# A change to a kernel

A Trainium2 kernel in raw Bass. Each change is traced through the code before it is run; then its result is given, and at the end why.

## The inputs

From the reference program:

~~~python
kernel_name = 'mk_adaln_attn_ffn_d2_seqx_r4_dc7b98'
~~~

The reference program's inputs, by name, type and shape:

~~~text
x: float32 [2, 1024, 256]
condB_tauraws: float32 [2]
cond_256: float32 [2, 64]
condB_bn2: float32 [2]
cond_1024: float32 [2, 256]
itok_B_0_2: int32 [2]
condB_zX: float32 [2]
condB_zY: float32 [2]
condB_zR: float32 [2]
itok_B_0_7: int32 [2]
L0_cond_tau_ctx: float32 []
L0_cond_Wg: float32 [256, 512]
L0_cond_bg: float32 [256]
L0_cond_Wn1: float32 [64, 256]
L0_cond_bn1: float32 [64]
L0_cond_Wsoma: float32 [256, 256]
L0_cond_bsoma: float32 [256]
L0_cond_Wtemp: float32 [256, 256]
L0_cond_btemp: float32 [256]
L0_cond_Wout: float32 [256, 256]
L0_cond_gamma: float32 [256]
L0_cond_beta: float32 [256]
L0_attn_ln1_w: float32 [256]
L0_attn_ln1_b: float32 [256]
L0_attn_in_proj_w: float32 [1160, 256]
L0_attn_conv_w: float32 [640, 4]
L0_attn_conv_b: float32 [640]
L0_attn_dt_bias: float32 [8]
L0_attn_A_log: float32 [8]
L0_attn_D: float32 [8]
L0_attn_norm_w: float32 [512]
L0_attn_out_proj_w: float32 [256, 512]
L0_attn_ln2_w: float32 [256]
L0_attn_ln2_b: float32 [256]
L0_attn_mlp_w1: float32 [1024, 256]
L0_attn_mlp_b1: float32 [1024]
L0_attn_mlp_w2: float32 [256, 1024]
L0_attn_mlp_b2: float32 [256]
L0_cond2_W1: float32 [256, 64]
L0_cond2_b1: float32 [64]
L0_cond2_v: float32 [64]
L0_ffn_keys: float32 [16, 256]
L0_ffn_w1: float32 [16, 1024, 256]
L0_ffn_b1: float32 [16, 1024]
L0_ffn_w2: float32 [16, 256, 1024]
L0_ffn_b2: float32 [16, 256]
L0_ffn_rw: float32 [16, 256]
L0_ffn_rb: float32 [16]
L1_attn_Wq: float32 [256, 256]
L1_attn_Wk: float32 [256, 256]
L1_attn_Wv: float32 [256, 256]
L1_attn_Wo: float32 [256, 256]
L1_attn_lambda_q1: float32 [32]
L1_attn_lambda_k1: float32 [32]
L1_attn_lambda_q2: float32 [32]
L1_attn_lambda_k2: float32 [32]
L1_attn_gamma: float32 [64]
L1_cond2_weight: float32 [8, 256, 256]
L1_cond2_bias: float32 [8, 256]
L1_ffn_wg: float32 [256, 8]
L1_ffn_w1: float32 [8, 256, 1024]
L1_ffn_b1: float32 [8, 1024]
L1_ffn_w2: float32 [8, 1024, 256]
L1_ffn_b2: float32 [8, 256]
~~~

## The kernel

This version passes the check below. Parts that the changes do not touch are left out, as marked.

~~~python
from contextlib import ExitStack
import numpy as np
import concourse.bass as bass
from concourse import mybir
F32 = mybir.dt.float32
I32 = mybir.dt.int32
U32 = mybir.dt.uint32
BF16 = mybir.dt.bfloat16
F32R = mybir.dt.float32r
ALU = mybir.AluOpType
ACT = mybir.ActivationFunctionType
AX = mybir.AxisListType
B, T, E = 2, 1024, 256
N = B * T
P = 128
NT = N // P
TB = T // P
EB = E // P
W = 512
# ... lines 20 to 23 left out
FF = 1024
FB = FF // P
E0, TOPK = 16, 4
# ... lines 27 to 38 left out
def offsets(table):
    at, out = 0, {}
# ... lines 41 to 46 left out
CONST_AT, NCONST = offsets(CONSTS)
def shape_constants():
    c = np.zeros((P, NCONST), np.float32)
    k = np.arange(P)
    def put(name, a):
        at, n = CONST_AT[name]
# ... lines 53 to 76 left out
def cond_phase(nc, k):
    ps, c = k.ps, k.col
    with ExitStack() as ctx:
        def sb(name, shape, dt=F32):
            return ctx.enter_context(nc.sbuf_tensor(name, shape, dt))
# ... lines 82 to 100 left out
        def _(sp):
# ... lines 102 to 112 left out
            sp.dma_start(k.X[:, :, 0:E], k.d["x"].rearrange("(i p) e -> p i e", p=P)).then_inc(k.s_x, 16)
# ... lines 114 to 118 left out
            sp.dma_start(k.b2a[:, :], k.d["b2a"]).then_inc(k.s_wB, 16)
# ... lines 120 to 124 left out
        def _(pe):
# ... lines 126 to 160 left out
            for i in range(NT):
# ... lines 162 to 165 left out
                for j in range(EB):
                    last = nc.tensor.matmul(ps[:, g % 8, h * E:(h + 1) * E], somT[:, j, i * P:(i + 1) * P],
                                            k.wout[:, j, :], start=(h == 0 and j == 0), stop=(j == EB - 1),
                                            skip_group_check=True)
# ... lines 170 to 198 left out
        def _(dve):
            then = chain(k, dve, "dve")
            nc.vector.memset(k.eps[:, :], EPS).then_inc(k.c_init, 1)
            nc.vector.memset(k.X[:, :, E:E + 1], 1.0).then_inc(k.c_init, 1)
# ... lines 203 to 209 left out
            for d in range(2):
                nc.vector.tensor_tensor(bw[:, :, d], bl[:, :, d], tmp[:, 6:8], ALU.subtract).then_inc(k.c_bdiff, 1)
            dve.wait_ge(k.s_wA, 16 * 5)
            for d in range(2):
                nc.vector.tensor_scalar(w2b[:, d, :], k.const("ones")[0:HID], c("wn2", d)[0:HID], None,
                                        ALU.mult).then_inc(k.c_w2b, 1)
# ... lines 216 to 258 left out
            for i in range(NT):
                g, h = OUT + i // 2, i % 2
                nc.vector.tensor_scalar(k.res0[:, i, :], ps[:, g % 8, h * E:(h + 1) * E], mv[:, i, 0:1],
                                        rstd[:, i:i + 1], ALU.subtract, ALU.mult).then_inc(k.c_norm, 1)
# ... lines 263 to 277 left out
            for i in range(NT):
                nc.vector.tensor_scalar(k.hn[:, i, :], k.res0[:, i, :], mv[:, i, 0:1], rstd[:, i:i + 1],
                                        ALU.subtract, ALU.mult).then_inc(k.c_hn, 1)
# ... lines 281 to 291 left out
def chain(k, eng, name):
    sem, count = k.chains[name]
    def then(ins):
        count[0] += 1
        ins.then_inc(sem, 1)
        eng.wait_ge(sem, count[0])
    return then
def transpose_phase(nc, k, src, dst, wname, bname, s, loads=None):
    with nc.Block() as block:
# ... lines 301 to 310 left out
        def evacuate(eng, which):
            for g in range(which, NW * EB, 2):
                w, f = g // EB, g % EB
                eng.wait_ge(s["mm"], g + 1)
# ... lines 315 to 333 left out
def inproj_phase(nc, k):
    ps = k.ps
    with ExitStack() as ctx:
        def sb(name, shape, dt=F32):
            return ctx.enter_context(nc.sbuf_tensor(name, shape, dt))
# ... lines 339 to 344 left out
        def _(pe):
# ... lines 346 to 363 left out
            nc.tensor.matmul(ps[0:DS, DT, P:2 * P], k.const("ones", 0, DS), k.dtA[:, :], start=False, stop=True,
                             skip_group_check=True).then_inc(k.i_cs, 1)
        @block.scalar
        def _(act):
            then = chain(k, act, "act")
            nc.scalar.activation(k.expA[:, :], k.row("alog", 0, NH), ACT.Exp).then_inc(k.i_expA, 1)
            for g in range(CB * NW):
# ... lines 371 to 378 left out
                at = 3 + (w % 2) * W
# ... lines 380 to 431 left out
def ssd_phase(nc, k):
    ps = k.ps
    Z, XT, BC, SEG, YD, YO, S = 0, 1, 2, 3, 5, 6, 7
    with ExitStack() as ctx:
        def sb(name, shape, dt=F32):
            return ctx.enter_context(nc.sbuf_tensor(name, shape, dt))
# ... lines 438 to 461 left out
        def _(pe):
            def prepare(i):
                tok = slice(i * P, (i + 1) * P)
                if i:
                    pe.wait_ge(k.m_xst, i)
                for f in range(4):
                    last = nc.tensor.transpose(ps[:, XT, f * P:(f + 1) * P], k.post[:, f, tok], k.const("ident"))
                last.then_inc(k.m_xt, 1)
                if i:
                    pe.wait_ge(k.m_bcu, 2 * i)
                nc.tensor.transpose(ps[:, BC, 0:DS], k.post[0:DS, 4, tok], k.const("ident", 0, DS)[0:DS, :])
                nc.tensor.matmul(ps[:, BC, P:2 * P], k.post[0:DS, 4, tok], k.CT[:, tok], start=True,
                                 stop=True).then_inc(k.m_bc, 1)
                pe.wait_ge(k.m_G, i + 1)
                if i:
                    pe.wait_ge(k.m_E, i)
                for q in range(NH):
                    last = nc.tensor.matmul(ps[:, SEG + q // 4, (q % 4) * P:(q % 4 + 1) * P], G[:, i % 2, q, :],
                                            k.const("le"), start=(q % 4 == 0), stop=True, skip_group_check=True)
                last.then_inc(k.m_seg, 1)
                if i:
                    pe.wait_ge(k.m_sz, i)
                for j in range(EB):
                    last = nc.tensor.matmul(ps[:, Z, :], k.hT[:, j, tok], k.win[:, j, 0:DI], start=(j == 0),
                                            stop=(j == EB - 1))
                last.then_inc(k.m_z, 1)
            def combine(i):
# ... lines 489 to 493 left out
                for q in range(NH):
                    last = nc.tensor.matmul(ps[:, YD, q * HD:(q + 1) * HD], M[:, i % 2, q, :],
                                            xdt[:, i % 2, q * HD:(q + 1) * HD], start=(q == 0), stop=True,
                                            skip_group_check=True)
# ... lines 498 to 516 left out
        def _(act):
# ... lines 518 to 521 left out
            for i in range(NT):
# ... lines 523 to 526 left out
                nc.scalar.copy(xst[:, i % 2, :], ps[:, XT, :]).then_inc(k.m_xst, 1)
# ... lines 528 to 571 left out
        def _(dve):
            then = chain(k, dve, "dve")
            def prepare(i):
                dve.wait_ge(k.m_bc, i + 1)
                if i >= 2:
                    dve.wait_ge(k.m_S, i - 1 - (i - 1) // TB)
                nc.vector.tensor_copy(Bt[:, i % 2, :], ps[:, BC, 0:DS]).then_inc(k.m_bcu, 1)
                if i:
                    dve.wait_ge(k.m_M, i)
                nc.vector.tensor_tensor(cbm[:, :], ps[:, BC, P:2 * P], k.const("le"), ALU.mult).then_inc(k.m_bcu, 1)
                dve.wait_ge(k.m_bcu, 2 * i + 2)
                dve.wait_ge(k.m_E, i + 1)
                if i >= 2:
                    dve.wait_ge(k.m_yd, i - 1)
                nc.vector.tensor_tensor(M[:, i % 2, :, :], Ex[:, :, :],
                                        cbm[:, :].unsqueeze(1).to_broadcast([P, NH, P]), ALU.mult).then_inc(k.m_M, 1)
                dve.wait_ge(k.m_tz, i + 1)
                nc.vector.scalar_tensor_tensor(sz[:, i % 2, :], sz[:, i % 2, :], 1.0, ps[:, Z, :], ALU.add,
                                               ALU.mult).then_inc(k.m_sz, 1)
# ... lines 591 to 621 left out
def outproj_phase(nc, k):
    ps = k.ps
    with ExitStack() as ctx:
        def sb(name, shape, dt=F32):
            return ctx.enter_context(nc.sbuf_tensor(name, shape, dt))
# ... lines 627 to 630 left out
        TR, OUT = 0, 4
# ... lines 632 to 690 left out
def load_mlp(k):
    def loads(sp):
# ... lines 693 to 695 left out
def mlp_phase(nc, k):
    ps = k.ps
    with ExitStack() as ctx:
        def parts(name, shape):
            return [ctx.enter_context(nc.sbuf_tensor(name + part, shape, F32R)) for part in "hl"]
        w1, w2 = parts("mw1_", [P, EB, FF]), parts("mw2_", [P, FB, E])
        hTp = parts("mhT_", [P, EB, N])
        hidp = parts("mhid_", [P, FB, W])
# ... lines 704 to 733 left out
        def _(act):
            act.wait_ge(k.s_mw, 16)
            nc.scalar.copy(w1[0][:, :, :], k.mw1[:, :, :]).then_inc(k.p_wh, 1)
            act.wait_ge(k.s_mw2, 16)
            nc.scalar.copy(w2[0][:, :, :], k.mw2[:, :, :]).then_inc(k.p_wh, 1)
# ... lines 739 to 745 left out
        def _(pool):
            for n, (parts_, whole) in enumerate(((w1, k.mw1), (w2, k.mw2))):
                pool.wait_ge(k.p_wh, n + 1)
                nc.gpsimd.tensor_tensor(parts_[1][:, :, :], whole[:, :, :], parts_[0][:, :, :],
                                        ALU.subtract).then_inc(k.p_w, 1)
        @block.vector
        def _(dve):
            for w in range(NW):
# ... lines 754 to 757 left out
                nc.vector.tensor_tensor(lo, x, hi, ALU.subtract).then_inc(k.p_in, 1)
            for w in range(NW):
                if w:
                    dve.wait_ge(k.p_down, 4 * w)
                for f in range(FB):
                    g = w * FB + f
                    dve.wait_ge(k.p_act, g + 1)
                    nc.vector.tensor_copy(hidp[0][:, f, :], hid[:, f, :]).then_inc(k.p_hi, 1)
                    dve.wait_ge(k.p_hi, g + 1)
                    nc.vector.tensor_tensor(hidp[1][:, f, :], hid[:, f, :], hidp[0][:, f, :],
                                            ALU.subtract).then_inc(k.p_lo, 1)
# ... lines 769 to 773 left out
def pool_phase(nc, k):
    ps = k.ps
    A, ROW, MISC, UU = 0, 2, 4, 5
    PO = (6, 7, 0, 1)
    with ExitStack() as ctx:
        def sb(name, shape, dt=F32):
            return ctx.enter_context(nc.sbuf_tensor(name, shape, dt))
# ... lines 781 to 789 left out
        it = sb("it", [P, B], I32)
# ... lines 791 to 846 left out
        def _(act):
# ... lines 848 to 852 left out
            for w in range(NW):
                act.wait_ge(k.q_row, w + 1)
                nc.scalar.copy(srow[:, w * W:(w + 1) * W], ps[:, ROW + w % 2, :]).then_inc(k.q_srow, 1)
# ... lines 856 to 864 left out
        def _(dve):
            then = chain(k, dve, "dve")
            nc.vector.tensor_scalar(vb[:, :], k.const("ones")[0:HID], k.col("c2v", 0)[0:HID], None,
                                    ALU.mult).then_inc(k.q_vb, 1)
# ... lines 869 to 884 left out
            for b in range(B):
                dve.wait_ge(k.q_srow, 2 * (b + 1))
                s = srow[:, b * T:(b + 1) * T]
                then(nc.vector.tensor_reduce(mx[:, :], s.rearrange("p (c t) -> p c t", c=TB), AX.X, ALU.max))
                nc.vector.tensor_tensor(ex[:, b, :], scol[:, b * TB:(b + 1) * TB], mx[:, :],
                                        ALU.subtract).then_inc(k.q_ex, 1)
                then(nc.vector.tensor_tensor(mxd[:, :], mx[0:8, :], k.const("ident", 0, 8)[0:8], ALU.mult))
                then(nc.vector.tensor_reduce(mxc[:, b:b + 1], mxd[:, :], AX.X, ALU.add))
                dve.wait_ge(k.q_exp, b + 1)
                nc.vector.tensor_tensor(e8[:, b, :, :], k.const("delta8", 0, 64).rearrange("p (c q) -> p c q", c=8),
# ... lines 895 to 900 left out
                blend(pen[:, :], (k.const("penp"), k.const("pens"), k.const("penc")), b)
                pb = k.const("penb", 0, 24)[0:8].rearrange("p (q c) -> p q c", q=3)
# ... lines 903 to 909 left out
                then(nc.vector.tensor_scalar(srev[:, 0:TB], k.const("cntp", 0, TB), -1.0, T + 1.0, ALU.mult, ALU.add))
                then(nc.vector.tensor_scalar(srev[:, TB:2 * TB], k.const("cntp", 0, TB), 0.0, T - 1.0, ALU.mult,
                                             ALU.add))
                blend(cb, (k.const("cntp", 0, TB), srev[:, 0:TB], srev[:, TB:2 * TB]), b)
# ... lines 914 to 917 left out
                then(nc.vector.tensor_tensor(den[:, i:i + 1], ps[:, PO[i % 4], E:E + 1], cnt[:, i:i + 1], ALU.mult))
                then(nc.vector.reciprocal(den[:, i:i + 1], den[:, i:i + 1]))
                nc.vector.tensor_scalar(pool_rows[:, i, :], ps[:, PO[i % 4], 0:E], den[:, i:i + 1], None,
                                        ALU.mult).then_inc(k.q_out, 1)
JT = dict(sel=0, n=17, base=33, free=49, pairs=66, blk=82)
JOB = 256
# ... lines 924 to 930 stand in the diff
        k2 = sb("k2", [P, EB, E0])
        G = sb("Gr", [P, EB, E0])
        rb = sb("rbk", [P, E0])
        lg = sb("lg", [P, NT, E0])
        v8 = sb("v8", [P, NT, 8])
        i8 = sb("i8", [P, NT, 8], U32)
# ... lines 937 to 941 left out
        a = sb("act", [1, E0, NB])
        rk = sb("rk", [1, E0, NB])
        nj = sb("nj", [1, 6, E0])
        big = sb("big", [1, E0 * NB * NB])
        lst = sb("lst", [1, E0, NB])
        perm = sb("perm", [1, E0, E0])
        jf = sb("jf", [1, JT["blk"] + E0 * NB])
        block = ctx.enter_context(nc.Block())
        @block.tensor
        def _(pe):
            pe.wait_ge(k.r_k2, 1)
            for j in range(EB):
                last = nc.tensor.matmul(ps[:, KK, 0:E0], k.const("ones"), k2[:, j, :], start=(j == 0),
# ... lines 955 to 957 left out
            for i in range(NT):
                for j in range(EB):
                    last = nc.tensor.matmul(ps[:, LG, i * E0:(i + 1) * E0], k.hT[:, j, i * P:(i + 1) * P], G[:, j, :],
                                            start=(i == 0 and j == 0), stop=(j == EB - 1), skip_group_check=True)
            last.then_inc(k.r_lg, 1)
            pe.wait_ge(k.r_wd, 1)
            nc.tensor.matmul(ps[:, CNT, 0:NT * E0], k.const("ones"), k.wE[:, :, :].rearrange("p e i -> p (e i)"),
                             start=True, stop=True).then_inc(k.r_cnt, 1)
            for g in range(NW):
                for t in range(4):
# ... lines 968 to 973 stand in the diff
            nc.scalar.activation(w4[:, :, :], w4[:, :, :], ACT.Exp).then_inc(k.r_exp, 1)
# ... lines 975 to 980 stand in the diff
            load_first_mixture(sp, k, 0, 0)
        @block.gpsimd
        def _(pool):
            for j in range(EB):
                nc.gpsimd.tensor_copy(k.hTh[:, j, :], k.hT[:, j, :]).then_inc(k.r_hi, 1)
            pool.wait_ge(k.r_lg, 1)
            for j in range(EB):
                pool.wait_ge(k.r_hi, j + 1)
                nc.gpsimd.tensor_tensor(k.hTl[:, j, :], k.hT[:, j, :], k.hTh[:, j, :], ALU.subtract)
        @block.vector
        def _(dve):
# ... lines 992 to 996 left out
            then(nc.vector.tensor_tensor(rb[:, :], k.row("rb", 0, E0), ps[:, KK, 0:E0], ALU.subtract))
            dve.wait_ge(k.r_lg, 1)
            then(nc.vector.tensor_tensor(lg[:, :, :], ps[:, LG, 0:NT * E0].rearrange("p (i e) -> p i e", e=E0),
# ... lines 1000 to 1005 left out
            nc.vector.tensor_tensor(w4[:, :, :], v8[:, :, 0:TOPK], v8[:, :, 0:1].to_broadcast([P, NT, TOPK]),
                                    ALU.subtract).then_inc(k.r_v, 1)
# ... lines 1008 to 1010 left out
            then(nc.vector.tensor_reduce(den[:, :], w4[:, :, :], AX.X, ALU.add))
# ... lines 1012 to 1015 left out
            for q in range(TOPK):
                wide = lambda ap: ap.to_broadcast([P, NT, E0])
                then(nc.vector.tensor_tensor(oh[:, :, :], k.const("iota", 0, E0).unsqueeze(1).to_broadcast([P, NT, E0]),
# ... lines 1019 to 1023 left out
            sums = ps[0:1, CNT, 0:NT * E0].rearrange("p (e b t) -> p e b t", e=E0, b=NB)
            then(nc.vector.tensor_reduce(a[:, :, :], sums, AX.X, ALU.add))
            then(nc.vector.tensor_scalar(a[:, :, :], a[:, :, :], 0.0, None, ALU.is_gt))
            then(nc.vector.tensor_reduce(nj[:, 0, :], a[:, :, :], AX.X, ALU.add))
# ... lines 1028 to 1040 left out
            def permute(out, values):
                then(nc.vector.tensor_tensor(pick, pm, values.to_broadcast([1, E0, E0]), ALU.mult))
                then(nc.vector.tensor_reduce(out, pick, AX.X, ALU.add))
            permute(jf[:, JT["sel"]:JT["sel"] + E0], iota.unsqueeze(1))
            then(nc.vector.memset(jf[:, JT["sel"] + E0:JT["n"]], 0.0))
            nc.vector.tensor_copy(k.jobs[:, 0:JT["n"]], jf[:, 0:JT["n"]]).then_inc(k.r_sel, 1)
            permute(jf[:, JT["n"]:JT["n"] + E0], nj[:, 0:1, :])
            then(nc.vector.memset(rk[:, :, 0:1], 0.0))
            for q in range(1, NB):
                then(nc.vector.tensor_tensor(rk[:, :, q:q + 1], rk[:, :, q - 1:q], a[:, :, q - 1:q], ALU.add))
            eq = big[:, 0:E0 * NB * NB].rearrange("p (e r b) -> p e r b", e=E0, r=NB)
            then(nc.vector.tensor_tensor(a[:, :, :], a[:, :, :], iota[:, 0:NB].unsqueeze(1).to_broadcast([1, E0, NB]),
                                         ALU.mult))
            for e in range(E0):
                then(nc.vector.tensor_tensor(eq[:, e], rk[:, e:e + 1, :].to_broadcast([1, NB, NB]),
                                             iota[:, 0:NB].unsqueeze(2).to_broadcast([1, NB, NB]), ALU.is_equal))
                then(nc.vector.tensor_tensor(eq[:, e], eq[:, e], a[:, e:e + 1, :].to_broadcast([1, NB, NB]), ALU.mult))
            then(nc.vector.tensor_reduce(lst[:, :, :], eq, AX.X, ALU.add))
            for q in range(NB):
                permute(jf[:, JT["blk"] + q:JT["blk"] + E0 * NB:NB], lst[:, :, q].unsqueeze(1))
# ... lines 1061 to 1063 left out
            then(nc.vector.tensor_reduce(jf[:, JT["pairs"]:JT["pairs"] + 1], nj[:, 3, 0:E0 // 2], AX.X, ALU.add))
# ... lines 1065 to 1068 left out
            then(nc.vector.tensor_tensor(jb, jb, jn, ALU.subtract))
            then(nc.vector.memset(jf[:, JT["free"]:JT["free"] + 2], 0.0))
            then(nc.vector.tensor_copy(jf[:, JT["free"] + 2:JT["free"] + E0 + 1], jf[:, JT["base"] + 1:JT["base"] + E0]))
            nc.vector.tensor_copy(k.jobs[:, JT["n"]:], jf[:, JT["n"]:])
def product3(nc, out, lhs, rhs, start, stop, **kw):
    for n, (a, b) in enumerate(((0, 0), (0, 1), (1, 0))):
        last = nc.tensor.matmul(out, lhs[a], rhs[b], start=(start and n == 0), stop=(stop and n == 2), **kw)
    return last
def job_entry(eng, k, name, at, limit):
    return eng.value_load(k.jobs[0:1, bass.ds(at + JT[name], 1)], min_val=0, max_val=limit)
def load_first_mixture(sp, k, s, q):
    e = job_entry(sp, k, "sel", s, E0 - 1)
    sp.dma_start(k.w1s[q][:, :, :], k.d["ew1"][bass.ds(e, 1)].squeeze(0)).then_inc(k.s_e[q], 16)
    sp.dma_start(k.w2s[q][:, :, :], k.d["ew2"][bass.ds(e, 1)].squeeze(0)).then_inc(k.s_e[q], 16)
    sp.dma_start(k.b1s[q][:, :], k.d["eb1"][bass.ds(e, 1)].squeeze(0)).then_inc(k.s_e[q], 16)
def experts_phase(nc, k):
    ps = k.ps
# ... lines 1086 to 1118 stand in the diff
        @block.sync
        def _(sp):
            pairs = entry(sp, "pairs", 0, E0 // 2)
# ... lines 1122 to 1151 stand in the diff
                    for j in range(EB):
                        last = product3(nc, ps[:, f // 2, (f % 2) * JOB:(f % 2 + 1) * JOB],
                                        [w[:, j, f * P:(f + 1) * P] for w in w1[q]],
                                        [k.hTh[:, j, tok], k.hTl[:, j, tok]], f % 2 == 0 and j == 0, j == EB - 1,
# ... lines 1156 to 1192 stand in the diff
            dve.sem_inc(k.e_lo, PAIRS)
# ... lines 1194 to 1204 stand in the diff
                    f = slice(2 * g, 2 * g + 2)
                    dve.wait_ge(k.e_act, n * FB + (FB + 2 * g + 2))
                    nc.vector.tensor_copy(hi[:, f, :], hid[:, f, :]).then_inc(k.e_dhi, 1)
                    dve.wait_ge(k.e_dhi, n * PAIRS + (g + 1))
                    nc.vector.tensor_tensor(lo[:, f, :], hid[:, f, :], hi[:, f, :], ALU.subtract).then_inc(k.e_lo, 1)
                for t in range(TILES):
                    dve.wait_ge(k.e_down, n * TILES + (TILES + t + 1))
                    dve.wait_ge(k.e_y, n * TILES + (TILES + t))
# ... lines 1213 to 1225 stand in the diff
        def sb(name, shape, dt=F32):
            return ctx.enter_context(nc.sbuf_tensor(name, shape, dt))
        nb = sb("nb", [P, EB, N])
        du = k.att[:, :, :].rearrange("p i e -> p (i e)").rearrange("p (f n) -> p f n", f=EB)
        z = sb("zc", [P, 2, B])
        block = ctx.enter_context(nc.Block())
        LAP, Q, K, V = 0, 8, 16, 24
# ... lines 1233 to 1237 left out
        def _(pe):
            for w in range(NW):
                for f in range(EB):
                    for j in range(EB):
                        last = nc.tensor.matmul(ps[:, EB * w + f, :],
                                                k.const("lap", j * E + f * P, P), k.hT[:, j, w * W:(w + 1) * W],
# ... lines 1244 to 1267 left out
        def _(act):
            for w in range(NW):
# ... lines 1270 to 1278 left out
                for f in range(EB):
                    act.wait_ge(k.l_qk, 4 * w + EB + f + 1)
                    nc.scalar.copy(k.kT[:, f, w * W:(w + 1) * W], ps[:, (K + EB * w + f) % 8, :]).then_inc(k.l_k, 1)
# ... lines 1282 to 1314 left out
def attention_phase(nc, k):
    ps = k.ps
    TR, PV = 4, 6
    with ExitStack() as ctx:
        def sb(name, shape, dt=F32):
            return ctx.enter_context(nc.sbuf_tensor(name, shape, dt))
# ... lines 1321 to 1337 left out
        at, first = 0, []
# ... lines 1339 to 1347 left out
        def _(pe):
# ... lines 1349 to 1363 left out
            def turn(n):
                pe.wait_ge(k.a_d, n + 1)
                for g, blks in enumerate(groups(n)):
                    if first[n] + g >= 2:
                        pe.wait_ge(k.a_ev, first[n] + g - 1)
# ... lines 1369 to 1372 left out
            def product(n):
# ... lines 1374 to 1376 left out
                for g, blks in enumerate(groups(n)):
                    pe.wait_ge(k.a_ev, first[n] + g + 1)
# ... lines 1379 to 1393 left out
        def _(act):
            act.wait_ge(k.a_lam, 1)
            nc.scalar.activation(lam[:, 64:66], lam[:, 64:66], ACT.Exp).then_inc(k.a_lexp, 1)
            def turn(n):
                for g, blks in enumerate(groups(n)):
                    act.wait_ge(k.a_tr, first[n] + g + 1)
# ... lines 1400 to 1404 left out
            def exponentials(n, u):
                wide = (unit(n)[1] + 1) * P
                act.wait_ge(k.a_max, 2 * n + u + 1)
                if n >= 3 and u == 0:
                    act.wait_ge(k.a_tr, first[n - 2])
# ... lines 1410 to 1418 left out
        def _(dve):
            then = chain(k, dve, "dve")
            nc.vector.tensor_copy(identb[:, :], k.const("ident")).then_inc(k.a_mask, 1)
            nc.vector.tensor_copy(maskb[:, :], k.const("causal")).then_inc(k.a_mask, 1)
# ... lines 1423 to 1509 left out
def subject_phase(nc, k):
    ps = k.ps
    with ExitStack() as ctx:
        def sb(name, shape, dt=F32):
            return ctx.enter_context(nc.sbuf_tensor(name, shape, dt))
        it = sb("it1", [1, B], I32)
# ... lines 1516 to 1530 left out
        LG, CUM = 0, 1
# ... lines 1532 to 1546 left out
        def _(pe):
# ... lines 1548 to 1557 left out
            for i in range(NT):
                for j in range(EB):
                    last = nc.tensor.matmul(ps[:, LG, i * E1:(i + 1) * E1], cT[:, j, i * P:(i + 1) * P],
                                            wgt[:, j, :], start=(i == 0 and j == 0), stop=(j == EB - 1),
                                            skip_group_check=True)
# ... lines 1563 to 1574 left out
            nc.tensor.matmul(ps[:, CUM, P:2 * P], k.const("ones"), o, start=True, stop=True).then_inc(k.u_cum, 1)
# ... lines 1576 to 1589 left out
        def _(dve):
# ... lines 1591 to 1601 left out
            nc.vector.tensor_tensor(lg[:, :, :], lg[:, :, :], v8[:, :, 0:1].to_broadcast(wide),
                                    ALU.subtract).then_inc(k.u_sub, 1)
# ... lines 1604 to 1626 left out
def dispatch_phase(nc, k):
    ps = k.ps
    with ExitStack() as ctx:
# ... lines 1630 to 1662 left out
        def _(act):
            act.wait_ge(k.s_f[0], 32)
            nc.scalar.copy(k.fp1[0][:, :, :], k.fw1[0][:, :, :]).then_inc(k.f_h1, 1)
            for g in range(ST // 2):
                act.wait_ge(k.v_tr, g + 1)
                nc.scalar.copy(k.xsT[0][:, :, g * 2 * P:(g + 1) * 2 * P], bank(g)).then_inc(k.v_hi, 1)
        @block.vector
        def _(dve):
# ... lines 1671 to 1673 left out
            nc.vector.tensor_tensor(k.fp1[1][:, :, :], k.fw1[0][:, :, :], k.fp1[0][:, :, :],
                                    ALU.subtract).then_inc(k.f_split, 1)
            dve.wait_ge(k.f_h2, 1)
            nc.vector.tensor_tensor(k.fp2[1][:, :, :], k.fw2[0][:, :, :], k.fp2[0][:, :, :],
                                    ALU.subtract).then_inc(k.f_split, 1)
            for g in range(ST // 2):
                at = slice(g * 2 * P, (g + 1) * 2 * P)
                dve.wait_ge(k.v_hi, g + 1)
                nc.vector.tensor_tensor(k.xsT[1][:, :, at], bank(g), k.xsT[0][:, :, at],
                                        ALU.subtract).then_inc(k.v_lo, 1)
# ... lines 1684 to 1686 left out
def capacity_phase(nc, k):
    ps = k.ps
    chunks = [(0, P), (P, P), (2 * P, CAP - 2 * P)]
    NC = len(chunks)
    with ExitStack() as ctx:
        def sb(name, shape, dt=F32):
            return ctx.enter_context(nc.sbuf_tensor(name, shape, dt))
        w1 = [k.fp1, [sb(f"fw1_{part}", [P, EB, FF], F32R) for part in "hl"]]
        w2 = [k.fp2, [sb(f"fw2_{part}", [P, FB, E], F32R) for part in "hl"]]
        RING = 4
        hid = sb("fhid", [P, RING, CAP])
        hidp = [sb(f"fhid{part}", [P, FB, CAP], F32R) for part in "hl"]
        yr = sb("yr", [P, 2, NC, E])
        block = ctx.enter_context(nc.Block())
        DOWN = 4
# ... lines 1702 to 1714 left out
        def _(pool):
            for e in range(1, E1):
                q = e % 2
                pool.wait_ge(k.f_h1, e + 1)
                nc.gpsimd.tensor_tensor(w1[q][1][:, :, :], k.fw1[q][:, :, :], w1[q][0][:, :, :],
                                        ALU.subtract).then_inc(k.f_split, 1)
                pool.wait_ge(k.f_h2, e + 1)
                nc.gpsimd.tensor_tensor(w2[q][1][:, :, :], k.fw2[q][:, :, :], w2[q][0][:, :, :],
                                        ALU.subtract).then_inc(k.f_split, 1)
# ... lines 1724 to 1747 left out
        def high_part(eng, copy, e, dst, src, done):
            if e >= 2:
                eng.wait_ge(k.f_down, NC * (e - 1))
            eng.wait_ge(k.s_f[e % 2], 32 * (e // 2 + 1))
            copy(dst[e % 2][0][:, :, :], src[e % 2][:, :, :]).then_inc(done, 1)
# ... lines 1753 to 1765 left out
        def _(dve):
            for e in range(E1):
# ... lines 1768 to 1771 left out
                for f in range(FB):
                    g = e * FB + f
                    dve.wait_ge(k.f_act, g + 1)
                    nc.vector.tensor_copy(hidp[0][:, f, :], hid[:, g % RING, :]).then_inc(k.f_dhi, 1)
                    dve.wait_ge(k.f_dhi, g + 1)
                    nc.vector.tensor_tensor(hidp[1][:, f, :], hid[:, g % RING, :], hidp[0][:, f, :],
                                            ALU.subtract).then_inc(k.f_lo, 1)
# ... lines 1779 to 1807 left out
def taken(nc):
    def take(names):
        handles = [nc.alloc_semaphore(name) for name in names.split()]
# ... lines 1811 to 1814 left out
def network(nc, d):
# ... lines 1816 to 1819 left out
    with ExitStack() as ctx:
        def sb(name, shape, dt=F32):
            return ctx.enter_context(nc.sbuf_tensor(name, shape, dt))
# ... lines 1823 to 1826 left out
        k.X = sb("X", [P, NT, E + 1])
        k.ps = ctx.enter_context(nc.psum_tensor("ps", [P, 8, W], F32))
        def piece(tensor, table, name, at, n):
            return tensor[:, table[name][0] + at:table[name][0] + at + n]
        k.col = lambda name, at, n=1: piece(k.cols, COL_AT, name, at, n)
        k.row = lambda name, at, n=1: piece(k.rows, ROW_AT, name, at, n)
        k.const = lambda name, at=0, n=P: piece(k.consts, CONST_AT, name, at, n)
        k.s_out, k.s_it1, k.s_wC = taken(nc)("s_out s_it1 s_wC")
        k.chains = {n: (ctx.enter_context(nc.semaphore(f"own_{n}")), [0]) for n in ("dve", "act", "pool")}
        first = taken(nc)
        k.s_small, k.s_rows, k.s_wA, k.s_wB, k.s_x, k.s_xT_0, k.s_xT_1 = first("s_small s_rows s_wA s_wB s_x s_xT_0 s_xT_1")
        k.s_xT_2, k.s_xT_3, k.c_mm, k.c_evac, k.c_ctx, k.c_w2b, k.c_blend = first("s_xT_2 s_xT_3 c_mm c_evac c_ctx c_w2b c_blend")
        k.c_sg, k.c_out, k.c_tau, k.c_bdiff, k.c_bexp, k.c_var, k.c_sd = first("c_sg c_out c_tau c_bdiff c_bexp c_var c_sd")
        k.c_dve, k.c_init, k.c_norm, k.c_aff, k.c_hn = first("c_dve c_init c_norm c_aff c_hn")
        k.i_dt, k.i_evac, k.i_mm, k.i_dtA, k.i_sp, k.i_cs, k.i_expA = first("i_dt i_evac i_mm i_dtA i_sp i_cs i_expA")
        k.i_abs, k.i_ln, k.i_conv, k.i_pad, k.i_silu, k.s_ct, k.s_mw = first("i_abs i_ln i_conv i_pad i_silu s_ct s_mw")
        k.m_xst, k.m_xt, k.m_bcu, k.m_bc, k.m_G, k.m_E, k.m_seg = first("m_xst m_xt m_bcu m_bc m_G m_E m_seg")
        k.m_sz, k.m_z, k.m_M, k.m_xdt, k.m_y2, k.m_yd, k.m_h = first("m_sz m_z m_M m_xdt m_y2 m_yd m_h")
        k.m_y1, k.m_yo, k.m_xdd, k.m_S, k.m_yg, k.m_ss, k.m_xD = first("m_y1 m_yo m_xdd m_S m_yg m_ss m_xD")
        k.o_evac, k.o_tr, k.o_x, k.o_mm, k.o_var, k.o_sd, k.o_add = first("o_evac o_tr o_x o_mm o_var o_sd o_add")
        k.p_act, k.p_up, k.p_x, k.p_down = first("p_act p_up p_x p_down")
# ... lines 1848 to 1854 stand in the diff
        k.q_dex, k.m_tz, k.s_mw2, k.p_w, k.p_wh = first("q_dex m_tz s_mw2 p_w p_wh")
        k.p_in, k.p_inh, k.p_hi, k.p_lo = first("p_in p_inh p_hi p_lo")
        k.s_xT = [k.s_xT_0, k.s_xT_1, k.s_xT_2, k.s_xT_3]
        k.s_e = [k.s_e_0, k.s_e_1]
        with ExitStack() as layer0:
            def arena(name, shape, dt=F32):
                return layer0.enter_context(nc.sbuf_tensor(name, shape, dt))
            k.win = arena("win", [P, EB, 1160])
            k.wop = arena("wop", [P, 4, E])
            k.c2w = arena("c2w", [P, EB, HID])
            k.keysT, k.rwT = (arena(n, [P, EB, E0]) for n in ("keysT", "rwT"))
            k.b2a = arena("b2a", [E0, E])
            k.hT = arena("hT", [P, EB, N])
# ... lines 1868 to 1886 left out
            with ExitStack() as mlp:
                k.mw1 = mlp.enter_context(nc.sbuf_tensor("mw1", [P, EB, FF], F32))
# ... lines 1889 to 1891 left out
            transpose_phase(nc, k, k.X, k.hT, None, None, {"mm": k.t_3})
            stream.close()
            k.hTh, k.hTl = (arena(n, [P, EB, N], F32R) for n in ("hTh", "hTl"))
            pooled = layer0.enter_context(ExitStack())
            k.pooled = pooled.enter_context(nc.sbuf_tensor("pooled", [P, NT, E], F32))
            pool_phase(nc, k)
            transpose_phase(nc, k, k.pooled, k.hT, None, None, {"mm": k.t_4})
            pooled.close()
            k.wE = arena("wE", [P, E0, NT])
            k.wT = k.win[:, :, :].rearrange("p j n -> p (j n)")[0:E0, 0:N]
            k.w1s = [arena(f"ew1s_{q}", [P, EB, FF]) for q in range(2)]
# ... lines 1903 to 1908 stand in the diff
        nc.all_engine_barrier()
        second = taken(nc)
        k.t_5, k.t_6, k.t_7, k.l_mm, k.l_qk, k.l_vm, k.l_du = second("t_5 t_6 t_7 l_mm l_qk l_vm l_du")
        k.l_q, k.l_k, k.l_v, k.l_nb, k.l_zero = second("l_q l_k l_v l_nb l_zero")
        k.a_exp, k.a_qk, k.a_d, k.a_ev, k.a_tr, k.a_att, k.a_pv = second("a_exp a_qk a_d a_ev a_tr a_att a_pv")
        k.a_mask, k.a_lam, k.a_lexp, k.a_max, k.n_sd, k.n_1, k.n_mm = second("a_mask a_lam a_lexp a_max n_sd n_1 n_mm")
# ... lines 1915 to 1922 left out
        with ExitStack() as layer1:
            def arena(name, shape, dt=F32):
                return layer1.enter_context(nc.sbuf_tensor(name, shape, dt))
            with ExitStack() as attn:
# ... lines 1927 to 1933 left out
                transpose_phase(nc, k, k.X, k.hT, None, None, {"mm": k.t_5})
# ... lines 1935 to 1941 left out
            k.put, k.take = arena("put", [P, NT], U32), arena("take", [P, NT], U32)
            k.gate = arena("gate", [P, NT])
            k.fw1 = [arena(f"fw1s_{q}", [P, EB, FF]) for q in range(2)]
            k.fw2 = [arena(f"fw2s_{q}", [P, FB, E]) for q in range(2)]
            k.fp1 = [arena(f"fp1_{part}", [P, EB, FF], F32R) for part in "hl"]
            k.fp2 = [arena(f"fp2_{part}", [P, FB, E], F32R) for part in "hl"]
            k.b2b = arena("b2b", [P, E1, E])
            k.xsT = [arena(f"xsT{part}", [P, EB, SLOTS], F32R) for part in "hl"]
            with nc.sbuf_tensor("rows2", [P, NT, E], F32) as k.rows2, nc.sbuf_tensor("hT2", [P, EB, N], F32) as k.hT:
                transpose_phase(nc, k, k.X, k.hT, None, None, {"mm": k.t_7})
# ... lines 1952 to 2019 left out
~~~

## The check

Each version is built for the chip and then run in the instruction-level simulator with its race detector on. The run must end, and the outputs must be finite and agree with the reference within bounds. A version can fail by a data race, a semaphore race, a deadlock, NaN or inf, wrong values, a read of memory that it has not written, or a refusal by the build. The simulator fills memory that was never written with NaN and refuses most reads of bytes that still belong to an earlier tile. The race detector takes semaphore waits and drains, with what follows from them, as order. Queue order serves between TensorE's matmuls and transposes, except in the row-tile case below; on another engine it does not order a compute instruction's write after an earlier compute instruction's read, whatever the distance. It also counts as data races, when nothing orders them, two engines on one PSUM bank and 32-partition quadrant, reads included; two matmuls from different row tiles of one tiling mode into one bank and quadrant; and two Pool instructions in which different Q7 cores both read or both write the same 16 partitions, the cores being counted from each operand's start partition. A wait on an engine's compute instruction covers its earlier compute instructions. Most reads of SBUF or PSUM bytes last written under another tensor's name are refused, padding included.

## Change 1, to the kernel above

~~~diff
--- before.py
+++ after.py
@@ -924,7 +924,8 @@
 NB = N // JOB
 def route_phase(nc, k):
     ps = k.ps
-    KK, LG, TR, CNT, BO = 0, 1, 2, 6, 7
+    KK, LG, TR, CNT = 0, 1, 2, 6
+    BO = (7, 0, 1)
     with ExitStack() as ctx:
         def sb(name, shape, dt=F32):
             return ctx.enter_context(nc.sbuf_tensor(name, shape, dt))
@@ -968,6 +969,17 @@
                     last = nc.tensor.transpose(ps[0:E0, TR + g, t * P:(t + 1) * P], wd[:, 4 * g + t, :],
                                                k.const("ident"))
                 last.then_inc(k.r_tr, 1)
+            for g in range(NT // 2):
+                if g >= 3:
+                    pe.wait_ge(k.r_b2, g - 2)
+                nc.tensor.matmul(ps[:, BO[g % 3], :].rearrange("p (t e) -> p t e", t=2), k.const("ident"),
+                                 k.X[:, 2 * g:2 * g + 2, 0:E], start=True, stop=True)
+                pe.wait_ge(k.r_wT, g // 2 + 1)
+                for t in range(2):
+                    last = nc.tensor.matmul(ps[:, BO[g % 3], t * E:(t + 1) * E],
+                                            k.wT[:, (2 * g + t) * P:(2 * g + t + 1) * P], k.b2a[:, :], start=False,
+                                            stop=True, skip_group_check=True)
+                last.then_inc(k.r_bo, 1)
         @block.scalar
         def _(act):
             act.wait_ge(k.r_v, 1)
@@ -975,6 +987,14 @@
             for g in range(NW):
                 act.wait_ge(k.r_tr, g + 1)
                 nc.scalar.copy(k.wT[:, g * W:(g + 1) * W], ps[0:E0, TR + g, :]).then_inc(k.r_wT, 1)
+            for g in range(NT // 2):
+                act.wait_ge(k.r_bo, g + 1)
+                nc.scalar.copy(k.X[:, 2 * g:2 * g + 2, 0:E],
+                               ps[:, BO[g % 3], :].rearrange("p (t e) -> p t e", t=2)).then_inc(k.r_b2, 1)
+            act.wait_ge(k.s_e[0], 48)
+            nc.scalar.copy(k.w1p[0][0][:, :, :], k.w1s[0][:, :, :]).then_inc(k.e_h1, 1)
+            nc.scalar.copy(k.b1p[0][:, :], k.b1s[0][:, :]).then_inc(k.e_h1, 1)
+            nc.scalar.copy(k.w2p[0][0][:, :, :], k.w2s[0][:, :, :]).then_inc(k.e_h1, 1)
         @block.sync
         def _(sp):
             sp.wait_ge(k.r_sel, 1)
@@ -1086,33 +1106,24 @@
     with ExitStack() as ctx:
         def sb(name, shape, dt=F32):
             return ctx.enter_context(nc.sbuf_tensor(name, shape, dt))
-        w1s, w2s, b1s = k.w1s, k.w2s, k.b1s
-        w1 = [[sb(f"ew1_{q}{part}", [P, EB, FF], F32R) for part in "hl"] for q in range(2)]
-        w2 = [[sb(f"ew2_{q}{part}", [P, FB, E], F32R) for part in "hl"] for q in range(2)]
-        b1 = [sb(f"eb1_{q}", [P, FB]) for q in range(2)]
+        w1s, w2s, b1s, w1, w2, b1 = k.w1s, k.w2s, k.b1s, k.w1p, k.w2p, k.b1p
         assert FB * JOB == N
         hid = k.hT[:, 0, :].rearrange("p (f t) -> p f t", f=FB)
         hidp = [sb(f"ehid{part}", [P, FB, JOB], F32R) for part in "hl"]
-        DOWN, BO, TILES = 4, 6, JOB // P
+        DOWN, TILES = 4, JOB // P
         PAIRS = FB // 2
         block = ctx.enter_context(nc.Block())
         def entry(eng, name, at, limit):
             return job_entry(eng, k, name, at, limit)
         def following(p, q):
             return (p * 2 + 1, 1, p + 1) if q == 0 else (p * 2 + 2, 0, p + 2)
-        def jobs(eng, each, prepare, begin=None):
+        def jobs(eng, each):
             pairs = entry(eng, "pairs", 0, E0 // 2)
-            if prepare:
-                prepare(0, 0, 1)
-            if begin:
-                begin()
             with eng.Fori(0, pairs) as p:
                 for q in range(2):
                     n = entry(eng, "n", p * 2 + q, NB)
                     base = entry(eng, "base", p * 2 + q, E0 * NB)
                     sel = entry(eng, "sel", p * 2 + q, E0 - 1)
-                    if prepare:
-                        prepare(*following(p, q))
                     with eng.Fori(0, n) as j:
                         blk = entry(eng, "blk", p * (2 * NB) + q * NB + j, NB - 1)
                         each(base + j, q, blk, p, sel)
@@ -1122,30 +1133,48 @@
             with sp.Fori(0, pairs) as p:
                 for q in range(2):
                     s, parity, loads = following(p, q)
-                    sp.wait_ge(k.e_split, s * 3 + 3)
+                    sp.wait_ge(k.e_s2, s + 1)
                     load_first_mixture(sp, k, s, parity)
         @block.gpsimd
         def _(pool):
-            pool.sem_inc(k.e_split, 6)
-            def low_parts(s, q, loads):
-                pool.wait_ge(k.e_h1, s + 1)
-                nc.gpsimd.tensor_tensor(w1[q][1][:, :, :], w1s[q][:, :, :], w1[q][0][:, :, :],
-                                        ALU.subtract).then_inc(k.e_split, 1)
-                pool.wait_ge(k.e_h2, s + 1)
-                nc.gpsimd.tensor_tensor(w2[q][1][:, :, :], w2s[q][:, :, :], w2[q][0][:, :, :],
-                                        ALU.subtract).then_inc(k.e_split, 1)
-                nc.gpsimd.tensor_copy(b1[q][:, :], b1s[q][:, :]).then_inc(k.e_split, 1)
+            pool.sem_inc(k.e_s2, 2)
+            def split(s, q, loads):
+                free = entry(pool, "free", s, E0 * NB)
+                pool.wait_ge(k.s_e[q], loads * 48)
+                pool.wait_ge(k.e_down, free * TILES + TILES)
+                nc.gpsimd.tensor_tensor(b1[q][:, :], b1s[q][:, :], k.const("ones", 0, FB), ALU.mult)
+                for j in range(EB):
+                    for c in range(FF // W):
+                        at = slice(c * W, (c + 1) * W)
+                        last = nc.gpsimd.tensor_copy(w1[q][0][:, j, at], w1s[q][:, j, at])
+                last.then_inc(k.e_cast, 1)
+                pool.wait_ge(k.e_cast, s * 2 - 1)
+                for j in range(EB):
+                    for c in range(FF // W):
+                        at = slice(c * W, (c + 1) * W)
+                        last = nc.gpsimd.tensor_tensor(w1[q][1][:, j, at], w1s[q][:, j, at], w1[q][0][:, j, at],
+                                                       ALU.subtract)
+                last.then_inc(k.e_s1, 1)
+                for f in range(0, FB, 2):
+                    last = nc.gpsimd.tensor_copy(w2[q][0][:, f:f + 2, :], w2s[q][:, f:f + 2, :])
+                last.then_inc(k.e_cast, 1)
+                pool.wait_ge(k.e_cast, s * 2)
+                for f in range(0, FB, 2):
+                    last = nc.gpsimd.tensor_tensor(w2[q][1][:, f:f + 2, :], w2s[q][:, f:f + 2, :],
+                                                   w2[q][0][:, f:f + 2, :], ALU.subtract)
+                last.then_inc(k.e_s2, 1)
             pairs = entry(pool, "pairs", 0, E0 // 2)
-            low_parts(0, 0, 1)
+            pool.wait_ge(k.e_s1, 1)
+            pool.wait_ge(k.e_s2, 3)
             with pool.Fori(0, pairs) as p:
                 for q in range(2):
-                    low_parts(*following(p, q))
+                    split(*following(p, q))
         @block.tensor
         def _(pe):
             pe.sem_inc(k.e_down, TILES)
             def job(n, q, blk, p, sel):
-                pe.wait_ge(k.e_split, p * 6 + (3 * q + 9))
                 tok = bass.ds(blk * JOB, JOB)
+                pe.wait_ge(k.e_s1, p * 2 + (q + 1))
                 for f in range(FB):
                     if f % 2 == 0:
                         pe.wait_ge(k.e_act, n * FB + (f + 2))
@@ -1156,37 +1185,28 @@
                                         skip_group_check=True)
                     if f % 2:
                         last.then_inc(k.e_up, 1)
-                for t in range(TILES):
-                    pe.wait_ge(k.e_y, n * TILES + (t + 1))
-                    for f in range(FB):
-                        if t == 0 and f % 2 == 0:
-                            pe.wait_ge(k.e_lo, n * PAIRS + (PAIRS + f // 2 + 1))
-                        last = product3(nc, ps[:, DOWN + t, 0:E], [h[:, f, t * P:(t + 1) * P] for h in hidp],
-                                        [w[:, f, :] for w in w2[q]], f == 0, f == FB - 1)
-                    last.then_inc(k.e_down, 1)
-            for i in range(NT):
-                if i >= 2:
-                    pe.wait_ge(k.r_b2, i - 1)
-                nc.tensor.matmul(ps[:, BO + i % 2, 0:E], k.wT[:, i * P:(i + 1) * P], k.b2a[:, :], start=True,
-                                 stop=True).then_inc(k.r_bo, 1)
-            jobs(pe, job, None)
+                pe.wait_ge(k.e_s2, p * 2 + (q + 3))
+                pe.wait_ge(k.e_y, n * TILES + TILES)
+                for g in range(PAIRS):
+                    pe.wait_ge(k.e_lo, n * PAIRS + (PAIRS + g + 1))
+                    for t in range(TILES):
+                        for f in (2 * g, 2 * g + 1):
+                            last = product3(nc, ps[:, DOWN + t, 0:E], [h[:, f, t * P:(t + 1) * P] for h in hidp],
+                                            [w[:, f, :] for w in w2[q]], f == 0, f == FB - 1)
+                        if g == PAIRS - 1:
+                            last.then_inc(k.e_down, 1)
+            jobs(pe, job)
         @block.scalar
         def _(act):
             act.sem_inc(k.e_act, FB)
-            def high_parts(s, q, loads):
-                free = entry(act, "free", s, E0 * NB)
-                act.wait_ge(k.e_y, free * TILES + TILES)
-                act.wait_ge(k.s_e[q], loads * 48)
-                nc.scalar.copy(w1[q][0][:, :, :], w1s[q][:, :, :]).then_inc(k.e_h1, 1)
             def job(n, q, blk, p, sel):
-                act.wait_ge(k.e_split, p * 6 + (3 * q + 9))
                 for f in range(FB):
                     if f % 2 == 0:
                         act.wait_ge(k.e_up, n * PAIRS + (f // 2 + 1))
                         act.wait_ge(k.e_lo, n * PAIRS + (f // 2 + 1))
                     nc.scalar.activation(hid[:, f, :], ps[:, f // 2, (f % 2) * JOB:(f % 2 + 1) * JOB], ACT.Gelu,
                                          bias=b1[q][:, f:f + 1]).then_inc(k.e_act, 1)
-            jobs(act, job, high_parts)
+            jobs(act, job)
         @block.vector
         def _(dve):
             dve.sem_inc(k.e_y, TILES)
@@ -1194,11 +1214,6 @@
             X2 = k.X[:, :, :].rearrange("p i e -> p (i e)")
             wE2 = k.wE[:, :, :].rearrange("p e i -> p (e i)")
             hi, lo = hidp
-            def high_parts(s, q, loads):
-                free = entry(dve, "free", s, E0 * NB)
-                dve.wait_ge(k.e_y, free * TILES + TILES)
-                dve.wait_ge(k.s_e[q], loads * 48)
-                nc.vector.tensor_copy(w2[q][0][:, :, :], w2s[q][:, :, :]).then_inc(k.e_h2, 1)
             def job(n, q, blk, p, e):
                 dve.wait_ge(k.e_down, n * TILES + TILES)
                 for g in range(PAIRS):
@@ -1213,13 +1228,11 @@
                     x = X2[:, bass.ds(blk * (TILES * (E + 1)) + t * (E + 1), E)]
                     nc.vector.scalar_tensor_tensor(x, ps[:, DOWN + t, 0:E], wE2[:, bass.ds(e * NT + blk * TILES + t, 1)],
                                                    x, ALU.mult, ALU.add).then_inc(k.e_y, 1)
-            def second_biases():
-                for i in range(NT):
-                    dve.wait_ge(k.r_bo, i + 1)
-                    nc.vector.tensor_tensor(k.X[:, i, 0:E], k.X[:, i, 0:E], ps[:, BO + i % 2, 0:E],
-                                            ALU.add).then_inc(k.r_b2, 1)
-                dve.wait_ge(k.r_b2, NT)
-            jobs(dve, job, high_parts, second_biases)
+            nc.vector.tensor_tensor(w1[0][1][:, :, :], w1s[0][:, :, :], w1[0][0][:, :, :],
+                                    ALU.subtract).then_inc(k.e_s1, 1)
+            nc.vector.tensor_tensor(w2[0][1][:, :, :], w2s[0][:, :, :], w2[0][0][:, :, :],
+                                    ALU.subtract).then_inc(k.e_s2, 1)
+            jobs(dve, job)
 def laplace_phase(nc, k):
     ps = k.ps
     with ExitStack() as ctx:
@@ -1848,7 +1861,7 @@
         k.r_k2, k.r_kk, k.r_G, k.r_lg, k.r_wd, k.r_cnt, k.r_tr = first("r_k2 r_kk r_G r_lg r_wd r_cnt r_tr")
         k.r_wT, k.r_b2, k.r_bo, k.r_v, k.r_exp, k.r_sel, k.e_y = first("r_wT r_b2 r_bo r_v r_exp r_sel e_y")
         k.e_act, k.e_up, k.e_down, k.s_e_0, k.s_e_1, k.r_hi = first("e_act e_up e_down s_e_0 s_e_1 r_hi")
-        k.e_split, k.e_h1, k.e_h2, k.e_lo, k.e_dhi = first("e_split e_h1 e_h2 e_lo e_dhi")
+        k.e_s1, k.e_s2, k.e_cast, k.e_h1, k.e_lo, k.e_dhi = first("e_s1 e_s2 e_cast e_h1 e_lo e_dhi")
         k.t_1, k.t_2, k.t_3, k.t_4, k.s_it = first("t_1 t_2 t_3 t_4 s_it")
         k.q_tanh, k.q_a, k.q_vb, k.q_srow, k.q_row, k.q_col, k.q_e8 = first("q_tanh q_a q_vb q_srow q_row q_col q_e8")
         k.q_U, k.q_sum, k.q_D, k.q_out, k.q_pool, k.q_ex, k.q_exp = first("q_U q_sum q_D q_out q_pool q_ex q_exp")
@@ -1903,6 +1916,9 @@
             k.w2s = [arena(f"ew2s_{q}", [P, FB, E]) for q in range(2)]
             k.b1s = [arena(f"eb1s_{q}", [P, FB]) for q in range(2)]
             k.jobs = arena("jobs", [1, JT["blk"] + E0 * NB], I32)
+            k.w1p = [[arena(f"ew1_{q}{part}", [P, EB, FF], F32R) for part in "hl"] for q in range(2)]
+            k.w2p = [[arena(f"ew2_{q}{part}", [P, FB, E], F32R) for part in "hl"] for q in range(2)]
+            k.b1p = [arena(f"eb1_{q}", [P, FB]) for q in range(2)]
             route_phase(nc, k)
             experts_phase(nc, k)
         nc.clear_and_free_semaphores(first.handles)
~~~

### Trace

1. The hunks, in order.
- route constants: `BO` becomes banks (7, 0, 1).
- route PE: 8 identity matmuls of `k.X` pairs plus two K=16 matmuls each; waits `r_b2` and `r_wT`, increments `r_bo`.
- route ACT: copies banks back to `k.X` (`r_b2`), then fills `w1p[0][0]`, `b1p[0]`, `w2p[0][0]` after `s_e[0]` reaches 48.
- experts setup: split weights come from `k`; `jobs` loses prepare/begin.
- experts SP: waits `e_s2`. Pool: a new `split` using `e_cast`, `e_s1`, `e_s2`, `e_down`.
- experts PE: new waits and a new down loop over banks 4 and 5. ACT and DVE: `high_parts` removed, and DVE gains two subtracts.
- names: `e_s1`, `e_s2`, `e_cast`; arenas `w1p`, `w2p`, `b1p`.

2. Route banks. Do the bias matmuls hit a bank still being read? g=0 takes bank 7, g=1 bank 0 (KK), g=2 bank 1 (LG), g=3 bank 7 again after `r_b2 >= 1`, g=7 bank 0 after `r_b2 >= 5`, which is g=4's copy out of bank 0. The DVE reads of KK and LG are the `rb` and `lg` lines. PE has already executed `pe.wait_ge(k.r_wd, 1)`; the line that increments `r_wd` is left out, but the weights it announces derive from `lg`, so the wait stands behind both reads. The DVE read of CNT is in bank 6 and the wT evacuations are in banks 2 to 5, all apart from 7, 0 and 1.

3. Accumulation. The identity matmul has `start=True` over 2 x 256 = 512 fp32 columns, one bank, all 128 partitions, so every bit is cleared and then set. The two K=16 matmuls with `start=False` write 256 columns each over 128 partitions and add. The Trainium skill's PSUM page says a matmul without first_mm adds where the bit is set, so X + w·b2a results. Is the full-height then 16-row pair a row-tile conflict? Both start at row 0, and they are not two different row tiles of one mode. `r_wT >= g//2+1` gives 1,1,2,2,..,4,4: each 512-token window feeds two pairs, which is right.

4. Ownership of X. PE reads pair g, `last.then_inc(k.r_bo, 1)` covers that read, and ACT waits `r_bo >= g+1` before writing. Later pairs are disjoint. The operand strides 257 elements between rows, with a contiguous inner 256; column E stays untouched. DVE no longer waits on `r_b2` in experts, because the writes now lie in the earlier Block. The same boundary carries `k.jobs[:, JT["n"]:]`, whose last DVE write has no increment, so the Block end orders completion.

5. First weights. ACT waits `s_e[0] >= 48`: three DMAs of 16, issued by SP after `r_sel`. DVE raises `r_sel` without needing those copies, so there is no cycle. `e_h1` gets 3 increments and no wait, and the Block end orders them for the DVE subtracts. Those subtracts write `w1[0][1]` and `w2[0][1]` under the same handles PE later reads. All reads of set 0 therefore have writers: hi and b1 from ACT, lo from DVE.

6. Counts on `e_s1` and `e_s2`. For set s, PE asks `e_s1 >= p*2+q+1 = s+1`; DVE supplies 1 for set 0 and Pool one per later set. It asks `e_s2 >= s+3`: Pool's initial 2, DVE's 1, then one per set. s=0: 1 and 3. s=1: 2 and 4. s=15: 16 and 18. All match.
SP for load s asks `e_s2 >= s+1`, meaning sets up to s-2 are split: s=1 asks 2, s=2 asks 3, s=16 asks 17. In Pool's `split` the w2 subtract is issued after the b1 and w1 reads on the same engine, so a wait on it covers them; for set 0 ACT's reads are ordered by the route Block's end, and DVE's w1 subtract precedes its w2 subtract; slot q's staging is free.

7. Could different increments meet a wait? `pool.sem_inc(k.e_s2, 2)` and DVE's increment of `e_s2` are unordered. A wait for 2 cannot pass on DVE's 1 alone, so Pool's increment is needed either way. A wait for 3 needs both, provided split(1) cannot increment first. Pool's `pool.wait_ge(k.e_s1, 1)` and `pool.wait_ge(k.e_s2, 3)` before its loop hold split(1) back. The mix on `e_s1` is held by the same lines. What remains is a detector that objects to two engines raising one semaphore even when each wait has one minimal set.

8. Pool `split`. s=1: `free`=0, `e_down >= 2` met by PE's `sem_inc`, `s_e[1] >= 48`. The casts end with `e_cast`=1, the wait is s*2-1 = 1, then the w2 casts give 2 and the wait is 2. s=2: 3 and 4. s=16: 31 and 32. The cast reader therefore always waits, and a wait on the last cast covers the earlier ones.
Does the rewrite of slot q destroy live data? `free[s]` is `base[s-1]`, the jobs of sets up to s-2; `e_down` reaches free*2+2 after those jobs. PE's w reads are then finished. ACT's read of `b1[q]` precedes `e_act`, which DVE waits on before `e_lo`, which PE waits on before its down matmuls: transitively ordered. Pool's own reads from set s-2 precede `e_s2`, hence the load, hence `s_e`. The largest index, s=16, reads `free` at 49+16=65, below `pairs` at 66, and `sel` index 16 is the memset zero.

9. ACT lost its `e_split` wait. It now reads `b1[q]` after `e_up`, which PE raises after `e_s1 >= s+1`; Pool's b1 multiply is issued before the w1 subtract carrying that increment. Covered.

10. PE down loop. For job n, `e_y >= 2n+2` says the previous job's reads of banks 4 and 5 are finished. g=0..3 waits `e_lo` 4n+5..4n+8. Per g, t=0 writes bank 4 and t=1 bank 5; start holds at f=0 only and stop at f=7, so two open groups live in separate banks. `e_down` rises twice per job, at the last g. DVE reads bank 4 after the first increment while PE may still be in bank 5: distinct banks. DVE's `dve.wait_ge(k.e_down, n * TILES + TILES)` still guards `hidp`, and `e_lo` needs only `e_act`, so no cycle forms.

11. Operands and space. Pool touches SBUF only; its F32 to F32R copies match the kept `k.hTh` copy. All operands start at partition 0, so each core keeps its own partitions. The split weights now coexist with route locals instead of arriving with `hidp` (16384 bytes). The visible route locals (`big` 4096, `lg`, `perm`, `jf`, `k2` and others) come to roughly 10 KB; some are left out, and the total cannot be formed, but the experts peak is unchanged.

12. No step produced a failure. The riskiest new access is the SP reload of slot 0 staging while DVE still subtracts from it, closed by `sp.wait_ge(k.e_s2, s + 1)` together with Pool's wait for 3 before its loop. The residual doubt is how the detector treats the shared `e_s2`. The forecast is a pass.

Verdict before the run: it passes the check (chance of passing: 75 in 100).

### Result

The version passed the check. It also gave the right result on a Trainium2 chip.

## Why change 1 passed

A near version failed with a semaphore race:

~~~text
SemaphoreRace: Pool (I-4811) increments semaphore 198:e_s1 from 1 to 2 and is not ordered after PE (I-11863)'s wait for it >= 1, which can be met by DVE (I-5565) (incremented it to 1) and also by this update: on hardware the wait may pass after either.
~~~

From that version to this one:

~~~diff
--- before.py
+++ after.py
@@ -1143,4 +1143,5 @@
                 pool.wait_ge(k.s_e[q], loads * 48)
                 pool.wait_ge(k.e_down, free * TILES + TILES)
+                nc.gpsimd.tensor_tensor(b1[q][:, :], b1s[q][:, :], k.const("ones", 0, FB), ALU.mult)
                 for j in range(EB):
                     for c in range(FF // W):
@@ -1148,5 +1149,4 @@
                         last = nc.gpsimd.tensor_copy(w1[q][0][:, j, at], w1s[q][:, j, at])
                 last.then_inc(k.e_cast, 1)
-                nc.gpsimd.tensor_copy(b1[q][:, :], b1s[q][:, :])
                 pool.wait_ge(k.e_cast, s * 2 - 1)
                 for j in range(EB):
@@ -1165,4 +1165,6 @@
                 last.then_inc(k.e_s2, 1)
             pairs = entry(pool, "pairs", 0, E0 // 2)
+            pool.wait_ge(k.e_s1, 1)
+            pool.wait_ge(k.e_s2, 3)
             with pool.Fori(0, pairs) as p:
                 for q in range(2):
~~~

The risk lay in two engines raising one semaphore. DVE supplies set 0's `e_s1` and `e_s2` increments, and Pool supplies those of every later set.

In the near version Pool entered its loop directly, so `split` for set 1 could raise `e_s1` without regard to DVE. PE's first wait, `e_s1 >= 1`, could then pass on Pool's increment before DVE had written `w1[0][1]`. The message names exactly this: Pool's update from 1 to 2, and a PE wait for 1 that either DVE or Pool can meet.

Here `pool.wait_ge(k.e_s1, 1)` stands before the loop. Before it only DVE can raise `e_s1`, so Pool's first increment always comes after DVE's and set 0's wait has one source. `pool.wait_ge(k.e_s2, 3)` does the same for PE's first `e_s2` wait: 3 is Pool's own 2 plus DVE's 1, so a Pool increment cannot stand in for DVE's. No run of a version that lacks only that second line is shown.

The deciding rule, that a wait must not be satisfiable by different unordered increments, comes from the message. The damage behind it follows from the code: PE could read set 0's low parts unfinished. This version also gave the right result on the chip.

The trace in hindsight. Step 7 decided it: it asked whether different increments could meet a wait and closed it with the two Pool waits before the loop. Its remaining doubt, that the detector might object to two engines raising one semaphore, is settled for this code by the pass.

Step 10 is false where it says "`e_lo` needs only `e_act`": its subtract also waits on `e_dhi`, and DVE's job starts with `dve.wait_ge(k.e_down, n * TILES + TILES)`. That value, 2n+2, is met by PE's initial 2 and the earlier jobs' increments, so there is still no cycle.

Step 2's release of banks 0 and 1 rested on the left-out line that increments `r_wd`; step 11 left the space total unformed.

To carry over. When a change splits the increments of one semaphore between two engines, check for each wait value whether the second engine could supply it before the first, and look for a wait that holds the second engine back until the first has incremented or until that wait has passed.
